# A change to a kernel

A Trainium2 kernel in raw Bass for eight cores. Each change is traced through the code before it is run; then its result is given, and at the end why.

## The inputs

From the reference program:

~~~python
kernel_name = 'mk_dlrm_tower_d1_rec_r8_507c0c'
~~~

The reference program's inputs, by name, type and shape, before any split over the cores:

~~~text
r_dense_x: float32 [2048, 128]
ids: int32 [2048, 26]
tbl_0: float32 [1000, 128]
tbl_1: float32 [1250, 128]
tbl_2: float32 [125000, 128]
tbl_3: float32 [1250, 128]
tbl_4: float32 [1000, 128]
tbl_5: float32 [1250, 128]
tbl_6: float32 [12500, 128]
tbl_7: float32 [1250, 128]
tbl_8: float32 [12500, 128]
tbl_9: float32 [12500, 128]
tbl_10: float32 [12500, 128]
tbl_11: float32 [12500, 128]
tbl_12: float32 [1000, 128]
tbl_13: float32 [1250, 128]
tbl_14: float32 [12500, 128]
tbl_15: float32 [1250, 128]
tbl_16: float32 [1250, 128]
tbl_17: float32 [1000, 128]
tbl_18: float32 [1000, 128]
tbl_19: float32 [12500, 128]
tbl_20: float32 [12500, 128]
tbl_21: float32 [1000, 128]
tbl_22: float32 [1250, 128]
tbl_23: float32 [1250, 128]
tbl_24: float32 [1250, 128]
tbl_25: float32 [1000, 128]
W_top1: float32 [479, 512]
b_top1: float32 [512]
W_top2: float32 [512, 256]
b_top2: float32 [256]
W_top3: float32 [256, 1]
~~~

## The kernel

This version passes the check below.

~~~python
from contextlib import ExitStack
import concourse.bass as bass
from concourse import mybir
F32 = mybir.dt.float32
F32R = mybir.dt.float32r
F16 = mybir.dt.float16
I32 = mybir.dt.int32
ALU = mybir.AluOpType
ACT = mybir.ActivationFunctionType
P = 128
NCORES = 8
NTILE = 2
BLK = NTILE * P
H1, H2 = 512, 256
NH1, NH2 = H1 // P, H2 // P
ROWS = (1000, 1250, 125000, 1250, 1000, 1250, 12500, 1250, 12500, 12500, 12500, 12500, 1000,
        1250, 12500, 1250, 1250, 1000, 1000, 12500, 12500, 1000, 1250, 1250, 1250, 1000)
NF = len(ROWS)
NHOT = 4
HOT = sorted(range(NF), key=lambda f: (ROWS[f], f))[:NHOT]
COLD = [f for f in range(NF) if f not in HOT]
NCOLD = len(COLD)
ORDER = [NF] + COLD + HOT
NEMB = 1 + NCOLD
PITCH = 32
NCH = [-(-ROWS[f] // P) for f in HOT]
CH0 = [sum(NCH[:t]) for t in range(NHOT + 1)]
PAIR = 2
NPAIR_HOT = NHOT // PAIR
assert NHOT % PAIR == 0
NSPLIT = 2
SPLIT_CH = max(NCH)
NPLACE = NPAIR_HOT
PER_BANK = 4
NGROUP = -(-NEMB // PER_BANK)
QUAD = 32
NQ = P // QUAD
SLOT = 64
PER_ZBANK = 512 // SLOT
NZBANK = QUAD // PER_ZBANK
NPART = 2
PART = QUAD // NPART
DOTS = NF
assert 2 * DOTS <= SLOT
NDIRECT = 4
FIRST_DIRECT = NF + 1 - NQ * NDIRECT
NREST = FIRST_DIRECT - 1
assert NREST * NREST <= P
REST, DENSE = NDIRECT, NDIRECT + 1
NSTEP = NDIRECT + 2
REST_FROM = 2
NPAIR = NF * (NF + 1) // 2
def direct_feature(j, k):
    return FIRST_DIRECT + NDIRECT * j + k
EARLY = [("O", 0), ("T", 0, 0), ("O", 1), ("T", 0, 1), ("O", 2), ("T", 0, 2), ("O", 3),
         ("T", 0, 3), ("T", 0, 4), ("T", 0, 5)]
LATE = [("T", 1, g) for g in range(NGROUP)]
FILLS = EARLY + LATE
NEARLY = len(EARLY)
FILL_OF = [FILLS.index(("O", t)) for t in range(NHOT)]
ONES_ROW, SIGN_ROW = NHOT, 32
SPREAD_ROWS = SIGN_ROW + NHOT
assert ONES_ROW < SIGN_ROW
def members(g):
    return range(PER_BANK * g, min(PER_BANK * (g + 1), NEMB))
def cold_members(g):
    return sum(m > 0 for m in members(g))
def pair_tables(j):
    return range(PAIR * j, PAIR * (j + 1))
def hot_runs(j):
    runs, at = [], 0
    for c in range(max(NCH[t] for t in pair_tables(j))):
        ts = [t for t in pair_tables(j) if c < NCH[t]]
        runs.append((c, ts, at))
        at += len(ts)
    return runs
def cols(s):
    return slice(P * s, P * (s + 1))
def last_fill(s):
    return max(n for n, f in enumerate(FILLS) if f[0] == "O" or f[1] == s) + 1
def build(nc, d, cold_tables, hot_tables, out):
    with ExitStack() as ctx:
        def sb(name, shape, dt=F32):
            return ctx.enter_context(nc.sbuf_tensor(name, shape, dt))
        def psum(name):
            return ctx.enter_context(nc.psum_tensor(name, [P, 512], F32))
        def sem(name):
            return ctx.enter_context(nc.semaphore(name))
        ids_lim = sb("ids_lim", [P, NTILE + 2, NCOLD], I32)
        ids_neg = sb("ids_neg", [P, NTILE, NCOLD], I32)
        ids_ok = sb("ids_ok", [P, NTILE, NCOLD], I32)
        hot_lim = sb("hot_lim", [NHOT, BLK + 2], I32)
        hot_ids = sb("hot_ids", [SPREAD_ROWS, BLK], F16)
        spread = sb("spread", [SPREAD_ROWS, NHOT, P], F16)
        behind = sb("behind", [P, NHOT, BLK], F16)
        emb = [sb(f"emb{s}", [P, NEMB, P]) for s in range(NTILE)]
        embT = sb("embT", [P, BLK, PITCH])
        raw = sb("raw", [P, CH0[NHOT], P])
        tab_hi = [sb(f"tab_hi{k}", [P, SPLIT_CH, P], F32R) for k in range(NSPLIT)]
        tab_lo = [sb(f"tab_lo{k}", [P, SPLIT_CH, P], F32R) for k in range(NSPLIT)]
        hot = [sb(f"hot{k}", [P, BLK * max(sum(NCH[t] for t in pair_tables(j)) for j in range(k, NPAIR_HOT, NPLACE))],
                  F32R) for k in range(NPLACE)]
        z = sb("z", [P, NSTEP, BLK])
        rest = sb("rest", [NREST, NREST, P])
        w1_sb = sb("w1_sb", [P, NSTEP, H1])
        w2_sb = sb("w2_sb", [P, NH1, H2])
        w3_sb = sb("w3_sb", [P, NH2])
        b1_sb = sb("b1_sb", [P, NH1])
        b2_sb = sb("b2_sb", [P, NH2])
        ident_sb = sb("ident_sb", [P, P])
        h1 = sb("h1", [P, NH1, BLK])
        h2 = sb("h2", [P, NH2, BLK])
        y = sb("y", [1, BLK])
        tp = [psum(f"tp{k}") for k in range(2)]
        hp = [psum(f"hp{k}") for k in range(2)]
        dots = ctx.enter_context(nc.psum_tensor("dots", [P, QUAD, SLOT], F32))
        zp = [dots[:, PER_ZBANK * k:PER_ZBANK * (k + 1), :].rearrange("p i g -> p (i g)") for k in range(NZBANK)]
        spread_bank = zp + [hp[1]]
        assert NPAIR_HOT <= len(spread_bank)
        def fill_bank(n):
            return (tp + hp)[n % 4] if n < NEARLY else tp[n % 2]
        def layer_bank(s, m):
            return hp[m % 2] if s == 0 else (hp + tp)[m]
        def dot_slots(i0, n):
            return dots[:, i0:i0 + n, 0:2 * DOTS].rearrange("p i (e g) -> p i e g", g=DOTS)
        ids_in = sem("ids_in")
        hot_in = sem("hot_in")
        spread_in = sem("spread_in")
        ident_in = sem("ident_in")
        w1_in = sem("w1_in")
        w2_in = sem("w2_in")
        dense_in = [sem(f"dense_in{s}") for s in range(NTILE)]
        dense_t_in = sem("dense_t_in")
        table_in = [sem(f"table_in{t}") for t in range(NHOT)]
        pad_zero = sem("pad_zero")
        hot_cleared = sem("hot_cleared")
        clamped = sem("clamped")
        hot_clamped = sem("hot_clamped")
        ids_spread = sem("ids_spread")
        behind_ready = sem("behind_ready")
        table_hi = sem("table_hi")
        table_lo = sem("table_lo")
        hot_made = sem("hot_made")
        gathered = [[sem(f"gathered{s}_{g}") for g in range(NGROUP)] for s in range(NTILE)]
        filled = sem("filled")
        emptied = sem("emptied")
        interacted = [sem(f"interacted{s}") for s in range(NTILE)]
        dots_by_vector = [sem(f"dots_by_vector{s}") for s in range(NTILE)]
        dots_by_scalar = [sem(f"dots_by_scalar{s}") for s in range(NTILE)]
        rest_by_vector = [sem(f"rest_by_vector{s}") for s in range(NTILE)]
        rest_by_scalar = [sem(f"rest_by_scalar{s}") for s in range(NTILE)]
        rest_in = [sem(f"rest_in{s}") for s in range(NTILE)]
        h1_full = [sem(f"h1_full{s}") for s in range(NTILE)]
        h1_ready = [sem(f"h1_ready{s}") for s in range(NTILE)]
        h2_full = [sem(f"h2_full{s}") for s in range(NTILE)]
        h2_ready = [sem(f"h2_ready{s}") for s in range(NTILE)]
        y_full = [sem(f"y_full{s}") for s in range(NTILE)]
        y_ready = sem("y_ready")
        stored = sem("stored")
        def hot_chunk(t, c):
            j = t // PAIR
            at = next(at + ts.index(t) for chunk, ts, at in hot_runs(j) if chunk == c)
            return hot[j % NPLACE][:, BLK * at:BLK * (at + 1)]
        def raw_of(t):
            return raw[:, CH0[t]:CH0[t] + NCH[t], :]
        block = ctx.enter_context(nc.Block())
        @block.sync
        def _(sp):
            def load_table(t):
                sp.dma_start(raw_of(t), hot_tables[t].rearrange("(p c) d -> p c d", c=NCH[t])).then_inc(table_in[t], 16)
            def load_dense(s):
                sp.dma_start(emb[s][:, 0, :], d["dense"][cols(s), :]).then_inc(dense_in[s], 16)
            sp.dma_start(ids_lim[:], d["ids_cold"]).then_inc(ids_in, 16)
            sp.dma_start(spread[:], d["spreading"]).then_inc(spread_in, 16)
            load_table(0)
            sp.dma_start(ident_sb[:], d["ident"]).then_inc(ident_in, 16)
            load_table(1)
            load_dense(0)
            for t in range(2, NHOT):
                load_table(t)
            load_dense(1)
            sp.dma_start(w1_sb[:], d["w1"]).then_inc(w1_in, 16)
            sp.dma_start(b1_sb[:], d["b1"]).then_inc(w1_in, 16)
            sp.dma_start(z[:, DENSE, :], d["dense_t"]).then_inc(dense_t_in, 16)
            sp.dma_start(w2_sb[:], d["w2"]).then_inc(w2_in, 16)
            sp.dma_start(b2_sb[:], d["b2"]).then_inc(w2_in, 16)
            sp.dma_start(w3_sb[:], d["w3"]).then_inc(w2_in, 16)
            for s in range(NTILE):
                sp.wait_ge(rest_by_vector[s], NPART)
                sp.wait_ge(rest_by_scalar[s], NPART)
                sp.dma_start(z[0:NREST * NREST, REST, cols(s)], rest[:]).then_inc(rest_in[s], 16)
            sp.wait_ge(y_ready, NTILE)
            sp.dma_start(out, y[:]).then_inc(stored, 16)
            sp.wait_ge(stored, 16)
        @block.gpsimd
        def _(pool):
            nc.gpsimd.memset(embT[:, :, NF + 1:PITCH], 0.0).then_inc(pad_zero, 1)
            pool.wait_ge(clamped, 3)
            for s in range(NTILE):
                for n in range(NCOLD):
                    nc.gpsimd.indirect_dma_start(
                        emb[s][:, 1 + n, :], None, cold_tables[n],
                        bass.IndirectOffsetOnAxis(ids_ok[:, s, n:n + 1], 0),
                    ).then_inc(gathered[s][(1 + n) // PER_BANK], 16)
        def place(copy, s, part, quadrants, rest_done, direct_done):
            for c in quadrants:
                row = QUAD * c + PART * part
                last = copy(rest[:, :, row:row + PART],
                            dot_slots(PART * part, PART)[QUAD * c:QUAD * c + NREST, :, c % 2, 0:NREST
                                                         ].rearrange("a i b -> a b i"))
            last.then_inc(rest_done, 1)
            for c in quadrants:
                row = P * s + QUAD * c + PART * part
                for j in range(NQ):
                    b = direct_feature(j, 0) - 1
                    last = copy(z[QUAD * j:QUAD * (j + 1), 0:NDIRECT, row:row + PART],
                                dot_slots(PART * part, PART)[QUAD * c:QUAD * (c + 1), :, c % 2, b:b + NDIRECT
                                                             ].rearrange("a i b -> a b i"))
            last.then_inc(direct_done, 1)
        @block.scalar
        def _(act):
            act.dma_start(hot_lim[:], d["ids_hot"]).then_inc(hot_in, 16)
            def keep_behind(j):
                act.wait_ge(ids_spread, j + 1)
                nc.scalar.copy(behind[:, PAIR * j:PAIR * (j + 1), :],
                               spread_bank[j][:].rearrange("p (t b) -> p t b", b=BLK)).then_inc(behind_ready, 1)
            def make_high(t):
                act.wait_ge(table_in[t], 16)
                if t >= NSPLIT:
                    act.wait_ge(filled, FILL_OF[t - NSPLIT] + 1)
                nc.scalar.copy(tab_hi[t % NSPLIT][:, 0:NCH[t], :], raw_of(t)).then_inc(table_hi, 1)
            def empty(n):
                act.wait_ge(filled, n + 1)
                bank = fill_bank(n)
                if FILLS[n][0] == "O":
                    nc.scalar.copy(embT[:, :, NEMB + FILLS[n][1]], bank[:, 0:BLK]).then_inc(emptied, 1)
                else:
                    _, s, g = FILLS[n]
                    m = members(g)
                    nc.scalar.copy(embT[:, cols(s), m[0]:m[-1] + 1].rearrange("d b f -> d f b"),
                                   bank[:, 0:P * len(m)].rearrange("d (f b) -> d f b", b=P)).then_inc(emptied, 1)
            def place_dots(s):
                if s > 0:
                    act.wait_ge(rest_in[s - 1], 16)
                for part in range(NPART):
                    act.wait_ge(interacted[s], part + 1)
                    place(nc.scalar.copy, s, part, (2, 3), rest_by_scalar[s], dots_by_scalar[s])
            def relu_first(s, m):
                act.wait_ge(h1_full[s], m + 1)
                nc.scalar.activation(h1[:, m, cols(s)], layer_bank(s, m)[:, 0:P], ACT.Relu, bias=b1_sb[:, m:m + 1]
                                     ).then_inc(h1_ready[s], 1)
            def relu_second(s):
                for n in range(NH2):
                    act.wait_ge(h2_full[s], n + 1)
                    nc.scalar.activation(h2[:, n, cols(s)], zp[n][:, 0:P], ACT.Relu, bias=b2_sb[:, n:n + 1]
                                         ).then_inc(h2_ready[s], 1)
            def output(s):
                act.wait_ge(y_full[s], 1)
                nc.scalar.copy(y[:, cols(s)], zp[2][0:1, 0:P]).then_inc(y_ready, 1)
            for j in range(NPAIR_HOT):
                keep_behind(j)
            rounded = 0
            for n in range(NEARLY):
                while rounded < min(NHOT, NSPLIT) and FILL_OF[rounded] - 1 <= n:
                    make_high(rounded)
                    rounded += 1
                empty(n)
                if rounded >= NSPLIT and rounded < NHOT and n >= FILL_OF[rounded - NSPLIT]:
                    make_high(rounded)
                    rounded += 1
            place_dots(0)
            act.wait_ge(w1_in, 32)
            empty(NEARLY)
            for m in range(NH1):
                relu_first(0, m)
            act.wait_ge(w2_in, 48)
            relu_second(0)
            empty(NEARLY + 1)
            output(0)
            for n in range(NEARLY + 2, len(FILLS)):
                empty(n)
            place_dots(1)
            for m in range(NH1):
                relu_first(1, m)
            relu_second(1)
            output(1)
        @block.vector
        def _(dve):
            nc.vector.memset(hot_ids[:], 1.0).then_inc(hot_cleared, 1)
            dve.wait_ge(ids_in, 16)
            ids_raw = ids_lim[:, 0:NTILE, :]
            rows, top = (ids_lim[:, NTILE + k:NTILE + k + 1, :].broadcast_to([P, NTILE, NCOLD]) for k in range(2))
            nc.vector.scalar_tensor_tensor(out=ids_neg[:], in0=ids_raw, scalar=0, in1=rows,
                                           op0=ALU.is_lt, op1=ALU.mult).then_inc(clamped, 1)
            dve.wait_ge(clamped, 1)
            nc.vector.tensor_tensor(ids_neg[:], ids_raw, ids_neg[:], ALU.add).then_inc(clamped, 1)
            dve.wait_ge(clamped, 2)
            nc.vector.scalar_tensor_tensor(out=ids_ok[:], in0=ids_neg[:], scalar=0, in1=top,
                                           op0=ALU.max, op1=ALU.min).then_inc(clamped, 1)
            dve.wait_ge(hot_in, 16)
            dve.wait_ge(hot_cleared, 1)
            hot_raw, hot_least, hot_top = hot_lim[:, 0:BLK], hot_lim[:, BLK:BLK + 1], hot_lim[:, BLK + 1:BLK + 2]
            nc.vector.tensor_scalar(hot_ids[0:NHOT, :], hot_raw, hot_least, hot_top, ALU.max, ALU.min)
            nc.vector.tensor_scalar(hot_ids[SIGN_ROW:SPREAD_ROWS, :], hot_raw, 0, None, ALU.is_lt
                                    ).then_inc(hot_clamped, 1)
            def make_hot(j):
                dve.wait_ge(behind_ready, j + 1)
                for c, ts, at in hot_runs(j):
                    last = nc.vector.tensor_scalar(
                        hot[j % NPLACE][:, BLK * at:BLK * (at + len(ts))].rearrange("p (t b) -> p t b", b=BLK),
                        behind[:, ts[0]:ts[-1] + 1, :], float(c), None, ALU.is_equal)
                last.then_inc(hot_made, 1)
            def make_low(t):
                dve.wait_ge(table_hi, t + 1)
                if t >= NSPLIT:
                    dve.wait_ge(filled, FILL_OF[t - NSPLIT] + 1)
                half = NCH[t] // 2
                for c in (slice(0, half), slice(half, NCH[t])):
                    last = nc.vector.tensor_tensor(tab_lo[t % NSPLIT][:, c, :], raw_of(t)[:, c, :],
                                                   tab_hi[t % NSPLIT][:, c, :].bitcast(F32), ALU.subtract)
                last.then_inc(table_lo, 1)
            for j in range(NPAIR_HOT):
                make_hot(j)
                for t in pair_tables(j):
                    make_low(t)
            for s in range(NTILE):
                if s > 0:
                    dve.wait_ge(rest_in[s - 1], 16)
                for part in range(NPART):
                    dve.wait_ge(interacted[s], part + 1)
                    place(nc.vector.tensor_copy, s, part, (0, 1), rest_by_vector[s], dots_by_vector[s])
        @block.tensor
        def _(pe):
            pe.wait_ge(spread_in, 16)
            pe.wait_ge(hot_clamped, 1)
            for t in range(NHOT):
                j, k = divmod(t, PAIR)
                last = nc.tensor.matmul(spread_bank[j][:, BLK * k:BLK * (k + 1)], spread[:, t, :], hot_ids[:],
                                        start=True, stop=True)
                if k == PAIR - 1:
                    last.then_inc(ids_spread, 1)
            def fill(n):
                bank = fill_bank(n)
                if FILLS[n][0] == "O":
                    t = FILLS[n][1]
                    pe.wait_ge(hot_made, t // PAIR + 1)
                    pe.wait_ge(table_lo, t + 1)
                else:
                    _, s, g = FILLS[n]
                    pe.wait_ge(gathered[s][g], 16 * cold_members(g))
                    if g == 0:
                        pe.wait_ge(dense_in[s], 16)
                before = [e for e in range(n) if fill_bank(e) is bank]
                if before:
                    pe.wait_ge(emptied, before[-1] + 1)
                if FILLS[n][0] == "O":
                    for c in range(NCH[t]):
                        nc.tensor.matmul(bank[:, 0:BLK], tab_hi[t % NSPLIT][:, c, :], hot_chunk(t, c),
                                         start=(c == 0), stop=False)
                        last = nc.tensor.matmul(bank[:, 0:BLK], tab_lo[t % NSPLIT][:, c, :], hot_chunk(t, c),
                                                start=False, stop=(c == NCH[t] - 1))
                else:
                    for k, m in enumerate(members(g)):
                        last = nc.tensor.transpose(bank[:, P * k:P * (k + 1)], emb[s][:, m, :], ident_sb[:])
                last.then_inc(filled, 1)
            def interact(s):
                pe.wait_ge(emptied, last_fill(s))
                for i in range(QUAD):
                    for h in range(2):
                        b = P * s + 2 * QUAD * h + 2 * i
                        last = nc.tensor.matmul(
                            dot_slots(i, 1)[2 * QUAD * h:2 * QUAD * (h + 1), 0, :, :],
                            embT[:, b:b + 2, :].rearrange("d e f -> d (e f)"), embT[:, b:b + 2, 1:NF + 1],
                            start=True, stop=True)
                    if i % PART == PART - 1:
                        last.then_inc(interacted[s], 1)
            def layer_part(s, m, k):
                rows = NREST * NREST if k == REST else P
                return nc.tensor.matmul(layer_bank(s, m)[:, 0:P], w1_sb[0:rows, k, P * m:P * (m + 1)],
                                        z[0:rows, k, cols(s)], start=(k == DENSE), stop=(k == REST))
            def first_layer(s, m):
                for k in range(NDIRECT):
                    layer_part(s, m, k)
            def second_layer(s):
                for m in range(NH1):
                    pe.wait_ge(h1_ready[s], m + 1)
                    for n in range(NH2):
                        last = nc.tensor.matmul(zp[n][:, 0:P], w2_sb[:, m, P * n:P * (n + 1)], h1[:, m, cols(s)],
                                                start=(m == 0), stop=(m == NH1 - 1))
                        if m == NH1 - 1:
                            last.then_inc(h2_full[s], 1)
            def output(s):
                pe.wait_ge(h2_ready[s], NH2)
                for n in range(NH2):
                    last = nc.tensor.matmul(zp[2][0:1, 0:P], w3_sb[:, n:n + 1], h2[:, n, cols(s)],
                                            start=(n == 0), stop=(n == NH2 - 1))
                last.then_inc(y_full[s], 1)
            pe.wait_ge(ident_in, 16)
            for n in range(NEARLY):
                if n == 3:
                    pe.wait_ge(behind_ready, NPAIR_HOT)
                fill(n)
            pe.wait_ge(pad_zero, 1)
            interact(0)
            fill(NEARLY)
            pe.wait_ge(w1_in, 32)
            pe.wait_ge(dense_t_in, 16)
            pe.wait_ge(dots_by_vector[0], NPART)
            pe.wait_ge(dots_by_scalar[0], NPART)
            for m in range(NH1):
                if m >= 2:
                    pe.wait_ge(h1_ready[0], m - 1)
                layer_part(0, m, DENSE)
                first_layer(0, m)
                if m == 0:
                    pe.wait_ge(rest_in[0], 16)
                layer_part(0, m, REST).then_inc(h1_full[0], 1)
            pe.wait_ge(w2_in, 48)
            second_layer(0)
            fill(NEARLY + 1)
            output(0)
            for n in range(NEARLY + 2, len(FILLS)):
                fill(n)
            pe.wait_ge(y_ready, 1)
            interact(1)
            for m in range(NH1):
                layer_part(1, m, DENSE)
            pe.wait_ge(dots_by_vector[1], NPART)
            pe.wait_ge(dots_by_scalar[1], NPART)
            for m in range(NH1):
                first_layer(1, m)
                if m < REST_FROM:
                    continue
                if m == REST_FROM:
                    pe.wait_ge(rest_in[1], 16)
                for done in range(0 if m == REST_FROM else m, m + 1):
                    layer_part(1, done, REST).then_inc(h1_full[1], 1)
            second_layer(1)
            output(1)
def pair_row(f, g):
    return f * (2 * NF + 1 - f) // 2 + g - f - 1
def kernel(**inputs):
    import numpy as np
    import concourse.bacc as bacc
    from concourse.bass_utils import run_bass_kernel_spmd
    ids = np.asarray(inputs["ids"])
    dense = np.asarray(inputs["r_dense_x"])
    batch = ids.shape[0]
    assert batch == NCORES * BLK
    w1 = np.asarray(inputs["W_top1"])
    w1_laid = np.zeros((NSTEP, P, H1), w1.dtype)
    for j in range(NQ):
        for k in range(NDIRECT):
            b = direct_feature(j, k)
            for a in range(b):
                w1_laid[k, QUAD * j + a] = w1[pair_row(*sorted((ORDER[a], ORDER[b])))]
    for b in range(1, NREST + 1):
        for a in range(b):
            w1_laid[REST, NREST * a + b - 1] = w1[pair_row(*sorted((ORDER[a], ORDER[b])))]
    w1_laid[DENSE] = w1[NPAIR:]
    spread = np.zeros((SPREAD_ROWS, NHOT, P), np.float16)
    for t in range(NHOT):
        spread[t, t] = 1
        spread[ONES_ROW, t] = -NCH[t] * np.arange(P)
        spread[SIGN_ROW + t, t] = ROWS[HOT[t]]
    limit = np.broadcast_to(np.array([[ROWS[f] for f in COLD], [ROWS[f] - 1 for f in COLD]], np.int32), (P, 2, NCOLD))
    hot_limit = np.array([[-ROWS[f], ROWS[f] - 1] for f in HOT], np.int32)
    same = {
        "w1": np.ascontiguousarray(w1_laid.transpose(1, 0, 2)),
        "b1": np.ascontiguousarray(np.asarray(inputs["b_top1"]).reshape(NH1, P).T),
        "w2": np.ascontiguousarray(np.asarray(inputs["W_top2"]).reshape(NH1, P, H2).transpose(1, 0, 2)),
        "b2": np.ascontiguousarray(np.asarray(inputs["b_top2"]).reshape(NH2, P).T),
        "w3": np.ascontiguousarray(np.asarray(inputs["W_top3"]).reshape(NH2, P).T),
        "ident": np.eye(P, dtype=np.float32),
        "spreading": spread,
    }
    for f in COLD:
        same[f"tbl_{f}"] = np.ascontiguousarray(inputs[f"tbl_{f}"])
    for t, f in enumerate(HOT):
        padded = np.zeros((P * NCH[t], P), np.float32)
        padded[:ROWS[f]] = inputs[f"tbl_{f}"]
        same[f"tbl_{f}"] = padded
    in_maps = []
    for core in range(NCORES):
        mine = slice(BLK * core, BLK * (core + 1))
        cold = ids[mine][:, COLD].reshape(NTILE, P, NCOLD).transpose(1, 0, 2)
        in_maps.append({
            "ids_cold": np.ascontiguousarray(np.concatenate([cold, limit], axis=1)),
            "ids_hot": np.ascontiguousarray(np.concatenate([ids[mine][:, HOT].T, hot_limit], axis=1)),
            "dense": np.ascontiguousarray(dense[mine]),
            "dense_t": np.ascontiguousarray(dense[mine].reshape(NTILE, 2, QUAD, 2, P).transpose(4, 0, 1, 3, 2)
                                            .reshape(P, BLK)),
            **same,
        })
    nc = bacc.Bacc("TRN2", target_bir_lowering=False, num_devices=NCORES)
    d = {name: nc.dram_tensor(name, a.shape, mybir.dt.from_np(a.dtype), kind="ExternalInput").ap()
         for name, a in in_maps[0].items()}
    out = nc.dram_tensor("out", (1, BLK), F32, kind="ExternalOutput").ap()
    build(nc, d, [d[f"tbl_{f}"] for f in COLD], [d[f"tbl_{f}"] for f in HOT], out)
    r = run_bass_kernel_spmd(nc, in_maps, core_ids=list(range(NCORES)))
    outs = [r.results[core]["out"].reshape(NTILE, 2, 2, QUAD).transpose(0, 1, 3, 2) for core in range(NCORES)]
    return np.concatenate([o.reshape(BLK, 1) for o in outs], axis=0)
~~~

## The check

Each version is built for the chip and then run in the instruction-level simulator with its race detector on. The run must end, and the outputs must be finite and agree with the reference within bounds. A version can fail by a data race, a semaphore race, a deadlock, NaN or inf, wrong values, a read of memory that it has not written, or a refusal by the build. The simulator fills memory that was never written with NaN and refuses most reads of bytes that still belong to an earlier tile. The race detector takes semaphore waits and drains, with what follows from them, as order. Queue order serves between TensorE's matmuls and transposes, except in the row-tile case below; on another engine it does not order a compute instruction's write after an earlier compute instruction's read, whatever the distance. It also counts as data races, when nothing orders them, two engines on one PSUM bank and 32-partition quadrant, reads included; two matmuls from different row tiles of one tiling mode into one bank and quadrant; and two Pool instructions in which different Q7 cores both read or both write the same 16 partitions, the cores being counted from each operand's start partition. A wait on an engine's compute instruction covers its earlier compute instructions. Most reads of SBUF or PSUM bytes last written under another tensor's name are refused, padding included.

## Change 1, to the kernel above

~~~diff
--- before.py
+++ after.py
@@ -16,23 +16,25 @@
 ROWS = (1000, 1250, 125000, 1250, 1000, 1250, 12500, 1250, 12500, 12500, 12500, 12500, 1000,
         1250, 12500, 1250, 1250, 1000, 1000, 12500, 12500, 1000, 1250, 1250, 1250, 1000)
 NF = len(ROWS)
-NHOT = 4
+NHOT = 10
 HOT = sorted(range(NF), key=lambda f: (ROWS[f], f))[:NHOT]
 COLD = [f for f in range(NF) if f not in HOT]
 NCOLD = len(COLD)
 ORDER = [NF] + COLD + HOT
-NEMB = 1 + NCOLD
 PITCH = 32
 NCH = [-(-ROWS[f] // P) for f in HOT]
 CH0 = [sum(NCH[:t]) for t in range(NHOT + 1)]
+LOADS = [[0], [1], [2, 3, 4], [5, 6, 7], [8, 9]]
+LOAD_OF = {t: n for n, ts in enumerate(LOADS) for t in ts}
 PAIR = 2
 NPAIR_HOT = NHOT // PAIR
 assert NHOT % PAIR == 0
-NSPLIT = 2
+NSPLIT = 3
 SPLIT_CH = max(NCH)
-NPLACE = NPAIR_HOT
+NPLACE = 2
 PER_BANK = 4
-NGROUP = -(-NEMB // PER_BANK)
+NGROUP = NCOLD // PER_BANK
+assert NCOLD % PER_BANK == 0
 QUAD = 32
 NQ = P // QUAD
 SLOT = 64
@@ -48,13 +50,12 @@
 assert NREST * NREST <= P
 REST, DENSE = NDIRECT, NDIRECT + 1
 NSTEP = NDIRECT + 2
-REST_FROM = 2
 NPAIR = NF * (NF + 1) // 2
 def direct_feature(j, k):
     return FIRST_DIRECT + NDIRECT * j + k
-EARLY = [("O", 0), ("T", 0, 0), ("O", 1), ("T", 0, 1), ("O", 2), ("T", 0, 2), ("O", 3),
-         ("T", 0, 3), ("T", 0, 4), ("T", 0, 5)]
-LATE = [("T", 1, g) for g in range(NGROUP)]
+EARLY = [("O", 0), ("O", 1), ("T", 0, 0), ("O", 2), ("T", 0, 1), ("O", 3), ("T", 0, 2), ("O", 4), ("O", 5),
+         ("T", 0, 3), ("O", 6), ("T", 1, 0), ("O", 7), ("T", 1, 1), ("O", 8), ("O", 9)]
+LATE = [("T", 1, 2), ("T", 1, 3)]
 FILLS = EARLY + LATE
 NEARLY = len(EARLY)
 FILL_OF = [FILLS.index(("O", t)) for t in range(NHOT)]
@@ -62,9 +63,7 @@
 SPREAD_ROWS = SIGN_ROW + NHOT
 assert ONES_ROW < SIGN_ROW
 def members(g):
-    return range(PER_BANK * g, min(PER_BANK * (g + 1), NEMB))
-def cold_members(g):
-    return sum(m > 0 for m in members(g))
+    return range(PER_BANK * g, PER_BANK * (g + 1))
 def pair_tables(j):
     return range(PAIR * j, PAIR * (j + 1))
 def hot_runs(j):
@@ -76,9 +75,18 @@
     return runs
 def cols(s):
     return slice(P * s, P * (s + 1))
+def laid_out(**widths):
+    at, parts = 0, {}
+    for name, width in widths.items():
+        parts[name] = slice(at, at + width)
+        at += width
+    return parts, at
+EARLY_PARTS, EARLY_WIDTH = laid_out(ident=P, dense_t=BLK)
+WEIGHT_PARTS, WEIGHT_WIDTH = laid_out(w1=NSTEP * H1 - H1, w2=NH1 * H2, w3=NH2, b1=NH1, b2=NH2, w1_dense=H1)
+SPREAD_PARTS, SPREAD_WIDTH = laid_out(ids=BLK + 2, weights=NHOT * P // 2)
 def last_fill(s):
     return max(n for n, f in enumerate(FILLS) if f[0] == "O" or f[1] == s) + 1
-def build(nc, d, cold_tables, hot_tables, out):
+def build(nc, d, cold_tables, out):
     with ExitStack() as ctx:
         def sb(name, shape, dt=F32):
             return ctx.enter_context(nc.sbuf_tensor(name, shape, dt))
@@ -89,25 +97,27 @@
         ids_lim = sb("ids_lim", [P, NTILE + 2, NCOLD], I32)
         ids_neg = sb("ids_neg", [P, NTILE, NCOLD], I32)
         ids_ok = sb("ids_ok", [P, NTILE, NCOLD], I32)
-        hot_lim = sb("hot_lim", [NHOT, BLK + 2], I32)
+        hot_load = sb("hot_load_sb", [SPREAD_ROWS, SPREAD_WIDTH], I32)
+        hot_lim = hot_load[0:NHOT, SPREAD_PARTS["ids"]]
+        spread = hot_load[:, SPREAD_PARTS["weights"]].bitcast(F16).rearrange("r (t p) -> r t p", p=P)
         hot_ids = sb("hot_ids", [SPREAD_ROWS, BLK], F16)
-        spread = sb("spread", [SPREAD_ROWS, NHOT, P], F16)
         behind = sb("behind", [P, NHOT, BLK], F16)
-        emb = [sb(f"emb{s}", [P, NEMB, P]) for s in range(NTILE)]
+        emb = [sb(f"emb{s}", [P, NCOLD, P]) for s in range(NTILE)]
         embT = sb("embT", [P, BLK, PITCH])
         raw = sb("raw", [P, CH0[NHOT], P])
         tab_hi = [sb(f"tab_hi{k}", [P, SPLIT_CH, P], F32R) for k in range(NSPLIT)]
         tab_lo = [sb(f"tab_lo{k}", [P, SPLIT_CH, P], F32R) for k in range(NSPLIT)]
         hot = [sb(f"hot{k}", [P, BLK * max(sum(NCH[t] for t in pair_tables(j)) for j in range(k, NPAIR_HOT, NPLACE))],
                   F32R) for k in range(NPLACE)]
-        z = sb("z", [P, NSTEP, BLK])
-        rest = sb("rest", [NREST, NREST, P])
-        w1_sb = sb("w1_sb", [P, NSTEP, H1])
-        w2_sb = sb("w2_sb", [P, NH1, H2])
-        w3_sb = sb("w3_sb", [P, NH2])
-        b1_sb = sb("b1_sb", [P, NH1])
-        b2_sb = sb("b2_sb", [P, NH2])
-        ident_sb = sb("ident_sb", [P, P])
+        rest = [emb[s][0:NREST, 0:NREST, :] for s in range(NTILE)]
+        early_sb = sb("early_sb", [P, EARLY_WIDTH])
+        ident_sb, dense_t = (early_sb[:, EARLY_PARTS[name]] for name in ("ident", "dense_t"))
+        z = sb("z", [P, DENSE, BLK])
+        weights_sb = sb("weights_sb", [P, WEIGHT_WIDTH])
+        w1_sb, w2_sb, w3_sb, b1_sb, b2_sb, w1_dense = (weights_sb[:, WEIGHT_PARTS[name]] for name in
+                                                       ("w1", "w2", "w3", "b1", "b2", "w1_dense"))
+        w1_sb = w1_sb.rearrange("p (k h) -> p k h", h=H1)
+        w2_sb = w2_sb.rearrange("p (m h) -> p m h", h=H2)
         h1 = sb("h1", [P, NH1, BLK])
         h2 = sb("h2", [P, NH2, BLK])
         y = sb("y", [1, BLK])
@@ -120,18 +130,19 @@
         def fill_bank(n):
             return (tp + hp)[n % 4] if n < NEARLY else tp[n % 2]
         def layer_bank(s, m):
-            return hp[m % 2] if s == 0 else (hp + tp)[m]
+            return hp[s][:, P * m:P * (m + 1)]
+        def second_bank(s, n):
+            return tp[s][:, P * n:P * (n + 1)]
+        def out_bank(s):
+            return tp[s][0:1, P * NH2:P * (NH2 + 1)]
         def dot_slots(i0, n):
             return dots[:, i0:i0 + n, 0:2 * DOTS].rearrange("p i (e g) -> p i e g", g=DOTS)
         ids_in = sem("ids_in")
         hot_in = sem("hot_in")
-        spread_in = sem("spread_in")
-        ident_in = sem("ident_in")
-        w1_in = sem("w1_in")
-        w2_in = sem("w2_in")
-        dense_in = [sem(f"dense_in{s}") for s in range(NTILE)]
-        dense_t_in = sem("dense_t_in")
-        table_in = [sem(f"table_in{t}") for t in range(NHOT)]
+        early_in = sem("early_in")
+        weights_in = sem("weights_in")
+        tables_in = [sem(f"tables_in{n}") for n in range(len(LOADS))]
+        dense_put = sem("dense_put")
         pad_zero = sem("pad_zero")
         hot_cleared = sem("hot_cleared")
         clamped = sem("clamped")
@@ -162,33 +173,24 @@
             at = next(at + ts.index(t) for chunk, ts, at in hot_runs(j) if chunk == c)
             return hot[j % NPLACE][:, BLK * at:BLK * (at + 1)]
         def raw_of(t):
-            return raw[:, CH0[t]:CH0[t] + NCH[t], :]
+            return raw[:, CH0[t]:CH0[t + 1], :]
         block = ctx.enter_context(nc.Block())
         @block.sync
         def _(sp):
-            def load_table(t):
-                sp.dma_start(raw_of(t), hot_tables[t].rearrange("(p c) d -> p c d", c=NCH[t])).then_inc(table_in[t], 16)
-            def load_dense(s):
-                sp.dma_start(emb[s][:, 0, :], d["dense"][cols(s), :]).then_inc(dense_in[s], 16)
+            def load_tables(n):
+                chunks = slice(CH0[LOADS[n][0]], CH0[LOADS[n][-1] + 1])
+                sp.dma_start(raw[:, chunks, :], d["hot_tables"][:, chunks, :]).then_inc(tables_in[n], 16)
             sp.dma_start(ids_lim[:], d["ids_cold"]).then_inc(ids_in, 16)
-            sp.dma_start(spread[:], d["spreading"]).then_inc(spread_in, 16)
-            load_table(0)
-            sp.dma_start(ident_sb[:], d["ident"]).then_inc(ident_in, 16)
-            load_table(1)
-            load_dense(0)
-            for t in range(2, NHOT):
-                load_table(t)
-            load_dense(1)
-            sp.dma_start(w1_sb[:], d["w1"]).then_inc(w1_in, 16)
-            sp.dma_start(b1_sb[:], d["b1"]).then_inc(w1_in, 16)
-            sp.dma_start(z[:, DENSE, :], d["dense_t"]).then_inc(dense_t_in, 16)
-            sp.dma_start(w2_sb[:], d["w2"]).then_inc(w2_in, 16)
-            sp.dma_start(b2_sb[:], d["b2"]).then_inc(w2_in, 16)
-            sp.dma_start(w3_sb[:], d["w3"]).then_inc(w2_in, 16)
+            load_tables(0)
+            load_tables(1)
+            sp.dma_start(early_sb[:], d["early"]).then_inc(early_in, 16)
+            for n in range(2, len(LOADS)):
+                load_tables(n)
+            sp.dma_start(weights_sb[:], d["weights"]).then_inc(weights_in, 16)
             for s in range(NTILE):
                 sp.wait_ge(rest_by_vector[s], NPART)
                 sp.wait_ge(rest_by_scalar[s], NPART)
-                sp.dma_start(z[0:NREST * NREST, REST, cols(s)], rest[:]).then_inc(rest_in[s], 16)
+                sp.dma_start(z[0:NREST * NREST, REST, cols(s)], rest[s]).then_inc(rest_in[s], 16)
             sp.wait_ge(y_ready, NTILE)
             sp.dma_start(out, y[:]).then_inc(stored, 16)
             sp.wait_ge(stored, 16)
@@ -199,13 +201,13 @@
             for s in range(NTILE):
                 for n in range(NCOLD):
                     nc.gpsimd.indirect_dma_start(
-                        emb[s][:, 1 + n, :], None, cold_tables[n],
+                        emb[s][:, n, :], None, cold_tables[n],
                         bass.IndirectOffsetOnAxis(ids_ok[:, s, n:n + 1], 0),
-                    ).then_inc(gathered[s][(1 + n) // PER_BANK], 16)
+                    ).then_inc(gathered[s][n // PER_BANK], 16)
         def place(copy, s, part, quadrants, rest_done, direct_done):
             for c in quadrants:
                 row = QUAD * c + PART * part
-                last = copy(rest[:, :, row:row + PART],
+                last = copy(rest[s][:, :, row:row + PART],
                             dot_slots(PART * part, PART)[QUAD * c:QUAD * c + NREST, :, c % 2, 0:NREST
                                                          ].rearrange("a i b -> a b i"))
             last.then_inc(rest_done, 1)
@@ -219,13 +221,13 @@
             last.then_inc(direct_done, 1)
         @block.scalar
         def _(act):
-            act.dma_start(hot_lim[:], d["ids_hot"]).then_inc(hot_in, 16)
+            act.dma_start(hot_load[:], d["hot_load"]).then_inc(hot_in, 16)
             def keep_behind(j):
                 act.wait_ge(ids_spread, j + 1)
                 nc.scalar.copy(behind[:, PAIR * j:PAIR * (j + 1), :],
                                spread_bank[j][:].rearrange("p (t b) -> p t b", b=BLK)).then_inc(behind_ready, 1)
             def make_high(t):
-                act.wait_ge(table_in[t], 16)
+                act.wait_ge(tables_in[LOAD_OF[t]], 16)
                 if t >= NSPLIT:
                     act.wait_ge(filled, FILL_OF[t - NSPLIT] + 1)
                 nc.scalar.copy(tab_hi[t % NSPLIT][:, 0:NCH[t], :], raw_of(t)).then_inc(table_hi, 1)
@@ -233,30 +235,27 @@
                 act.wait_ge(filled, n + 1)
                 bank = fill_bank(n)
                 if FILLS[n][0] == "O":
-                    nc.scalar.copy(embT[:, :, NEMB + FILLS[n][1]], bank[:, 0:BLK]).then_inc(emptied, 1)
+                    nc.scalar.copy(embT[:, :, 1 + NCOLD + FILLS[n][1]], bank[:, 0:BLK]).then_inc(emptied, 1)
                 else:
                     _, s, g = FILLS[n]
                     m = members(g)
-                    nc.scalar.copy(embT[:, cols(s), m[0]:m[-1] + 1].rearrange("d b f -> d f b"),
+                    nc.scalar.copy(embT[:, cols(s), 1 + m[0]:2 + m[-1]].rearrange("d b f -> d f b"),
                                    bank[:, 0:P * len(m)].rearrange("d (f b) -> d f b", b=P)).then_inc(emptied, 1)
-            def place_dots(s):
-                if s > 0:
-                    act.wait_ge(rest_in[s - 1], 16)
-                for part in range(NPART):
-                    act.wait_ge(interacted[s], part + 1)
-                    place(nc.scalar.copy, s, part, (2, 3), rest_by_scalar[s], dots_by_scalar[s])
+            def place_dots(s, part):
+                act.wait_ge(interacted[s], part + 1)
+                place(nc.scalar.copy, s, part, (2, 3), rest_by_scalar[s], dots_by_scalar[s])
             def relu_first(s, m):
                 act.wait_ge(h1_full[s], m + 1)
-                nc.scalar.activation(h1[:, m, cols(s)], layer_bank(s, m)[:, 0:P], ACT.Relu, bias=b1_sb[:, m:m + 1]
+                nc.scalar.activation(h1[:, m, cols(s)], layer_bank(s, m), ACT.Relu, bias=b1_sb[:, m:m + 1]
                                      ).then_inc(h1_ready[s], 1)
             def relu_second(s):
                 for n in range(NH2):
                     act.wait_ge(h2_full[s], n + 1)
-                    nc.scalar.activation(h2[:, n, cols(s)], zp[n][:, 0:P], ACT.Relu, bias=b2_sb[:, n:n + 1]
+                    nc.scalar.activation(h2[:, n, cols(s)], second_bank(s, n), ACT.Relu, bias=b2_sb[:, n:n + 1]
                                          ).then_inc(h2_ready[s], 1)
             def output(s):
                 act.wait_ge(y_full[s], 1)
-                nc.scalar.copy(y[:, cols(s)], zp[2][0:1, 0:P]).then_inc(y_ready, 1)
+                nc.scalar.copy(y[:, cols(s)], out_bank(s)).then_inc(y_ready, 1)
             for j in range(NPAIR_HOT):
                 keep_behind(j)
             rounded = 0
@@ -268,20 +267,20 @@
                 if rounded >= NSPLIT and rounded < NHOT and n >= FILL_OF[rounded - NSPLIT]:
                     make_high(rounded)
                     rounded += 1
-            place_dots(0)
-            act.wait_ge(w1_in, 32)
-            empty(NEARLY)
+            for part in range(NPART):
+                place_dots(0, part)
+            for n in range(NEARLY, len(FILLS)):
+                empty(n)
+            for part in range(NPART):
+                place_dots(1, part)
+            act.wait_ge(weights_in, 16)
             for m in range(NH1):
                 relu_first(0, m)
-            act.wait_ge(w2_in, 48)
-            relu_second(0)
-            empty(NEARLY + 1)
-            output(0)
-            for n in range(NEARLY + 2, len(FILLS)):
-                empty(n)
-            place_dots(1)
             for m in range(NH1):
                 relu_first(1, m)
+                if m == 1:
+                    relu_second(0)
+            output(0)
             relu_second(1)
             output(1)
         @block.vector
@@ -305,6 +304,8 @@
                                     ).then_inc(hot_clamped, 1)
             def make_hot(j):
                 dve.wait_ge(behind_ready, j + 1)
+                if j >= NPLACE:
+                    dve.wait_ge(filled, FILL_OF[PAIR * (j - NPLACE) + PAIR - 1] + 1)
                 for c, ts, at in hot_runs(j):
                     last = nc.vector.tensor_scalar(
                         hot[j % NPLACE][:, BLK * at:BLK * (at + len(ts))].rearrange("p (t b) -> p t b", b=BLK),
@@ -321,17 +322,21 @@
                 last.then_inc(table_lo, 1)
             for j in range(NPAIR_HOT):
                 make_hot(j)
+                if j == 1:
+                    dve.wait_ge(early_in, 16)
+                    for s in range(NTILE):
+                        nc.vector.tensor_copy(embT[:, cols(s), 0].rearrange("d (h i e) -> d h e i", h=2, e=2),
+                                              dense_t[:, cols(s)].rearrange("d (h e i) -> d h e i", h=2, e=2)
+                                              ).then_inc(dense_put, 1)
                 for t in pair_tables(j):
                     make_low(t)
             for s in range(NTILE):
-                if s > 0:
-                    dve.wait_ge(rest_in[s - 1], 16)
                 for part in range(NPART):
                     dve.wait_ge(interacted[s], part + 1)
                     place(nc.vector.tensor_copy, s, part, (0, 1), rest_by_vector[s], dots_by_vector[s])
         @block.tensor
         def _(pe):
-            pe.wait_ge(spread_in, 16)
+            pe.wait_ge(hot_in, 16)
             pe.wait_ge(hot_clamped, 1)
             for t in range(NHOT):
                 j, k = divmod(t, PAIR)
@@ -347,9 +352,7 @@
                     pe.wait_ge(table_lo, t + 1)
                 else:
                     _, s, g = FILLS[n]
-                    pe.wait_ge(gathered[s][g], 16 * cold_members(g))
-                    if g == 0:
-                        pe.wait_ge(dense_in[s], 16)
+                    pe.wait_ge(gathered[s][g], 16 * PER_BANK)
                 before = [e for e in range(n) if fill_bank(e) is bank]
                 if before:
                     pe.wait_ge(emptied, before[-1] + 1)
@@ -361,80 +364,68 @@
                                                 start=False, stop=(c == NCH[t] - 1))
                 else:
                     for k, m in enumerate(members(g)):
-                        last = nc.tensor.transpose(bank[:, P * k:P * (k + 1)], emb[s][:, m, :], ident_sb[:])
+                        last = nc.tensor.transpose(bank[:, P * k:P * (k + 1)], emb[s][:, m, :], ident_sb)
                 last.then_inc(filled, 1)
-            def interact(s):
-                pe.wait_ge(emptied, last_fill(s))
-                for i in range(QUAD):
+            def interact(s, part):
+                if part == 0:
+                    pe.wait_ge(emptied, last_fill(s))
+                    pe.wait_ge(dense_put, s + 1)
+                if s > 0:
+                    pe.wait_ge(dots_by_vector[s - 1], part + 1)
+                    pe.wait_ge(dots_by_scalar[s - 1], part + 1)
+                for i in range(PART * part, PART * (part + 1)):
                     for h in range(2):
                         b = P * s + 2 * QUAD * h + 2 * i
                         last = nc.tensor.matmul(
                             dot_slots(i, 1)[2 * QUAD * h:2 * QUAD * (h + 1), 0, :, :],
                             embT[:, b:b + 2, :].rearrange("d e f -> d (e f)"), embT[:, b:b + 2, 1:NF + 1],
                             start=True, stop=True)
-                    if i % PART == PART - 1:
-                        last.then_inc(interacted[s], 1)
-            def layer_part(s, m, k):
-                rows = NREST * NREST if k == REST else P
-                return nc.tensor.matmul(layer_bank(s, m)[:, 0:P], w1_sb[0:rows, k, P * m:P * (m + 1)],
-                                        z[0:rows, k, cols(s)], start=(k == DENSE), stop=(k == REST))
+                last.then_inc(interacted[s], 1)
             def first_layer(s, m):
+                columns = slice(P * m, P * (m + 1))
+                nc.tensor.matmul(layer_bank(s, m), w1_dense[:, columns], dense_t[:, cols(s)], start=True, stop=False)
                 for k in range(NDIRECT):
-                    layer_part(s, m, k)
+                    nc.tensor.matmul(layer_bank(s, m), w1_sb[:, k, columns], z[:, k, cols(s)],
+                                     start=False, stop=False)
+                pe.wait_ge(rest_in[s], 16)
+                nc.tensor.matmul(layer_bank(s, m), w1_sb[0:NREST * NREST, REST, columns],
+                                 z[0:NREST * NREST, REST, cols(s)], start=False, stop=True).then_inc(h1_full[s], 1)
             def second_layer(s):
-                for m in range(NH1):
-                    pe.wait_ge(h1_ready[s], m + 1)
-                    for n in range(NH2):
-                        last = nc.tensor.matmul(zp[n][:, 0:P], w2_sb[:, m, P * n:P * (n + 1)], h1[:, m, cols(s)],
+                for n in range(NH2):
+                    for m in range(NH1):
+                        pe.wait_ge(h1_ready[s], m + 1)
+                        last = nc.tensor.matmul(second_bank(s, n), w2_sb[:, m, P * n:P * (n + 1)], h1[:, m, cols(s)],
                                                 start=(m == 0), stop=(m == NH1 - 1))
-                        if m == NH1 - 1:
-                            last.then_inc(h2_full[s], 1)
+                    last.then_inc(h2_full[s], 1)
             def output(s):
                 pe.wait_ge(h2_ready[s], NH2)
                 for n in range(NH2):
-                    last = nc.tensor.matmul(zp[2][0:1, 0:P], w3_sb[:, n:n + 1], h2[:, n, cols(s)],
+                    last = nc.tensor.matmul(out_bank(s), w3_sb[:, n:n + 1], h2[:, n, cols(s)],
                                             start=(n == 0), stop=(n == NH2 - 1))
                 last.then_inc(y_full[s], 1)
-            pe.wait_ge(ident_in, 16)
+            pe.wait_ge(early_in, 16)
             for n in range(NEARLY):
                 if n == 3:
                     pe.wait_ge(behind_ready, NPAIR_HOT)
                 fill(n)
             pe.wait_ge(pad_zero, 1)
-            interact(0)
-            fill(NEARLY)
-            pe.wait_ge(w1_in, 32)
-            pe.wait_ge(dense_t_in, 16)
-            pe.wait_ge(dots_by_vector[0], NPART)
-            pe.wait_ge(dots_by_scalar[0], NPART)
+            for part in range(NPART):
+                interact(0, part)
+            for n in range(NEARLY, len(FILLS)):
+                fill(n)
+            for part in range(NPART):
+                interact(1, part)
+            pe.wait_ge(weights_in, 16)
             for m in range(NH1):
-                if m >= 2:
-                    pe.wait_ge(h1_ready[0], m - 1)
-                layer_part(0, m, DENSE)
                 first_layer(0, m)
-                if m == 0:
-                    pe.wait_ge(rest_in[0], 16)
-                layer_part(0, m, REST).then_inc(h1_full[0], 1)
-            pe.wait_ge(w2_in, 48)
-            second_layer(0)
-            fill(NEARLY + 1)
-            output(0)
-            for n in range(NEARLY + 2, len(FILLS)):
-                fill(n)
-            pe.wait_ge(y_ready, 1)
-            interact(1)
-            for m in range(NH1):
-                layer_part(1, m, DENSE)
             pe.wait_ge(dots_by_vector[1], NPART)
             pe.wait_ge(dots_by_scalar[1], NPART)
-            for m in range(NH1):
-                first_layer(1, m)
-                if m < REST_FROM:
-                    continue
-                if m == REST_FROM:
-                    pe.wait_ge(rest_in[1], 16)
-                for done in range(0 if m == REST_FROM else m, m + 1):
-                    layer_part(1, done, REST).then_inc(h1_full[1], 1)
+            first_layer(1, 0)
+            first_layer(1, 1)
+            second_layer(0)
+            first_layer(1, 2)
+            output(0)
+            first_layer(1, 3)
             second_layer(1)
             output(1)
 def pair_row(f, g):
@@ -448,7 +439,7 @@
     batch = ids.shape[0]
     assert batch == NCORES * BLK
     w1 = np.asarray(inputs["W_top1"])
-    w1_laid = np.zeros((NSTEP, P, H1), w1.dtype)
+    w1_laid = np.zeros((DENSE, P, H1), w1.dtype)
     for j in range(NQ):
         for k in range(NDIRECT):
             b = direct_feature(j, k)
@@ -457,7 +448,6 @@
     for b in range(1, NREST + 1):
         for a in range(b):
             w1_laid[REST, NREST * a + b - 1] = w1[pair_row(*sorted((ORDER[a], ORDER[b])))]
-    w1_laid[DENSE] = w1[NPAIR:]
     spread = np.zeros((SPREAD_ROWS, NHOT, P), np.float16)
     for t in range(NHOT):
         spread[t, t] = 1
@@ -465,38 +455,47 @@
         spread[SIGN_ROW + t, t] = ROWS[HOT[t]]
     limit = np.broadcast_to(np.array([[ROWS[f] for f in COLD], [ROWS[f] - 1 for f in COLD]], np.int32), (P, 2, NCOLD))
     hot_limit = np.array([[-ROWS[f], ROWS[f] - 1] for f in HOT], np.int32)
+    def whole(parts, width, **arrays):
+        laid = np.zeros((P, width), np.float32)
+        for name, part in parts.items():
+            if name in arrays:
+                laid[:, part] = arrays[name]
+        return laid
+    hot_tables = np.zeros((P, CH0[NHOT], P), np.float32)
+    for t, f in enumerate(HOT):
+        padded = np.zeros((P * NCH[t], P), np.float32)
+        padded[:ROWS[f]] = inputs[f"tbl_{f}"]
+        hot_tables[:, CH0[t]:CH0[t + 1]] = padded.reshape(P, NCH[t], P)
     same = {
-        "w1": np.ascontiguousarray(w1_laid.transpose(1, 0, 2)),
-        "b1": np.ascontiguousarray(np.asarray(inputs["b_top1"]).reshape(NH1, P).T),
-        "w2": np.ascontiguousarray(np.asarray(inputs["W_top2"]).reshape(NH1, P, H2).transpose(1, 0, 2)),
-        "b2": np.ascontiguousarray(np.asarray(inputs["b_top2"]).reshape(NH2, P).T),
-        "w3": np.ascontiguousarray(np.asarray(inputs["W_top3"]).reshape(NH2, P).T),
-        "ident": np.eye(P, dtype=np.float32),
-        "spreading": spread,
+        "hot_tables": hot_tables,
+        "weights": whole(
+            WEIGHT_PARTS, WEIGHT_WIDTH,
+            w1=w1_laid.transpose(1, 0, 2).reshape(P, -1), w1_dense=w1[NPAIR:],
+            w2=np.asarray(inputs["W_top2"]).reshape(NH1, P, H2).transpose(1, 0, 2).reshape(P, -1),
+            w3=np.asarray(inputs["W_top3"]).reshape(NH2, P).T,
+            b1=np.asarray(inputs["b_top1"]).reshape(NH1, P).T, b2=np.asarray(inputs["b_top2"]).reshape(NH2, P).T),
     }
     for f in COLD:
         same[f"tbl_{f}"] = np.ascontiguousarray(inputs[f"tbl_{f}"])
-    for t, f in enumerate(HOT):
-        padded = np.zeros((P * NCH[t], P), np.float32)
-        padded[:ROWS[f]] = inputs[f"tbl_{f}"]
-        same[f"tbl_{f}"] = padded
     in_maps = []
     for core in range(NCORES):
         mine = slice(BLK * core, BLK * (core + 1))
         cold = ids[mine][:, COLD].reshape(NTILE, P, NCOLD).transpose(1, 0, 2)
+        hot_load = np.zeros((SPREAD_ROWS, SPREAD_WIDTH), np.int32)
+        hot_load[0:NHOT, SPREAD_PARTS["ids"]] = np.concatenate([ids[mine][:, HOT].T, hot_limit], axis=1)
+        hot_load[:, SPREAD_PARTS["weights"]] = spread.reshape(SPREAD_ROWS, -1).view(np.int32)
+        dense_t = dense[mine].reshape(NTILE, 2, QUAD, 2, P).transpose(4, 0, 1, 3, 2).reshape(P, BLK)
         in_maps.append({
             "ids_cold": np.ascontiguousarray(np.concatenate([cold, limit], axis=1)),
-            "ids_hot": np.ascontiguousarray(np.concatenate([ids[mine][:, HOT].T, hot_limit], axis=1)),
-            "dense": np.ascontiguousarray(dense[mine]),
-            "dense_t": np.ascontiguousarray(dense[mine].reshape(NTILE, 2, QUAD, 2, P).transpose(4, 0, 1, 3, 2)
-                                            .reshape(P, BLK)),
+            "hot_load": hot_load,
+            "early": whole(EARLY_PARTS, EARLY_WIDTH, ident=np.eye(P), dense_t=dense_t),
             **same,
         })
     nc = bacc.Bacc("TRN2", target_bir_lowering=False, num_devices=NCORES)
     d = {name: nc.dram_tensor(name, a.shape, mybir.dt.from_np(a.dtype), kind="ExternalInput").ap()
          for name, a in in_maps[0].items()}
     out = nc.dram_tensor("out", (1, BLK), F32, kind="ExternalOutput").ap()
-    build(nc, d, [d[f"tbl_{f}"] for f in COLD], [d[f"tbl_{f}"] for f in HOT], out)
+    build(nc, d, [d[f"tbl_{f}"] for f in COLD], out)
     r = run_bass_kernel_spmd(nc, in_maps, core_ids=list(range(NCORES)))
     outs = [r.results[core]["out"].reshape(NTILE, 2, 2, QUAD).transpose(0, 1, 3, 2) for core in range(NCORES)]
     return np.concatenate([o.reshape(BLK, 1) for o in outs], axis=0)
~~~

### Trace

1. The hunks in order.
 - Constants: `NHOT` 4→10, `NSPLIT` 2→3, `NPLACE = 2`, `NGROUP = NCOLD // PER_BANK`; new `LOADS`, `EARLY`, `LATE`.
 - `laid_out` packs the inputs; `early_sb`, `weights_sb` and `hot_load` replace separate tensors.
 - `emb` loses the dense slot, `rest` becomes a view of `emb[s]`, `z` drops DENSE.
 - PSUM: `layer_bank` is `hp[s][:, P*m:P*(m+1)]`; `second_bank` and `out_bank` lie in `tp[s]`.
 - Semaphores: `early_in`, `weights_in`, `tables_in`, `dense_put` replace the old load semaphores.
 - SP, Pool, ACT, DVE and PE: grouped loads, shifted slots, new tile order, `interact(s, part)`, new layer order.
 - Host: packed arrays.

2. Sizes. HOT holds seven tables of 1000 rows and three of 1250, so `NCH` is 8 seven times and 10 three times, and `CH0[10] = 86`. `NCOLD = 16`, `NGROUP = 4`. SBUF bytes per partition: ids 512, hot_load 3592, hot_ids 512, behind 5120, emb 16384, embT 32768, raw 44032, tab_hi and tab_lo 30720, hot 20480+18432, early 1536, z 5120, weights 16424, h1 4096, h2 2048, y 1024. The total is 202800, against about 208 KiB usable. It fits.

3. Spreading. `SPREAD_ROWS = 42`, `ONES_ROW = 10`. `hot_load` is [42, 898] int32; columns 258..897 bitcast to 1280 fp16 values, which is 10×128. Row 10 holds at most 1270 in magnitude and ids reach 1250 in magnitude, all exact in fp16. The DMA writes all 42 rows under this tensor's name, and PE waits `hot_in` and `hot_clamped`. Five pairs use four zp banks and `hp[1]`. Does a fill hit `hp[1]` too soon? It is first used at n=3, behind `pe.wait_ge(behind_ready, NPAIR_HOT)`. That closes it.

4. Fills and rounding. `FILL_OF` is 0,1,3,5,7,8,10,12,14,15. ACT: high(0) and high(1) before empty(0); high(2) before empty(2), high(3) after it; high(4) after empty(3), high(5) after empty(4), high(6) after empty(5), high(7) after empty(7), high(8) after empty(8), high(9) after empty(10). Each comes before ACT waits for the fill that needs it: O6 is fill 10, O9 is fill 15. `tab_hi[t % 3]` is rewritten after `filled >= FILL_OF[t-3]+1`, and that fill waited `table_lo`, so DVE's read of it is covered too. No cycle appears.

5. `hot` reuse. make_hot(2) waits `filled >= 2` (O1 done), make_hot(3) waits 6 (O3), make_hot(4) waits 9 (O5). Pair 3 needs 18 chunks in `hot1`, which has 18; pair 4 needs 20 in `hot0`, which has 20. The `filled` wait in `make_hot` closes this.

6. Loads. `LOADS` covers tables 0..9 once. `hot_tables[:, CH0[t]:CH0[t+1]] = padded.reshape(P, NCH[t], P)` keeps row p*NCH+c at partition p, chunk c. `tables_in[LOAD_OF[t]]` receives one increment of 16. Each `gathered[s][g]` receives 4×16, matching `16 * PER_BANK`.

7. Does the dense feature reach embT in the right order? `dense_t` columns run (h, e, i), while embT batch order is 64h+2i+e. The copy reads `"d (h e i) -> d h e i"` and writes `"d (h i e) -> d h e i"`, so each value goes to its batch column. It follows `early_in`, and PE waits `dense_put >= s + 1`. Slot 0, cold slots 1..16, hot slots 17..26 and padding 27..31 cover all 32.

8. `rest[s]` as a view of `emb[s]`: can a write meet a transpose or a gather? `place` follows `interacted[s]`; PE reached that point after all fills of tile s, which waited the gathers. The name is unchanged. The two tiles have separate areas, so the removed `rest_in[s - 1]` waits guard nothing now. SP still waits both rest semaphores for `NPART`.

9. Dots reuse. Part 0 covers slots 0..15 (banks 0 and 1), part 1 banks 2 and 3. `interact(1, part)` waits `dots_by_vector[0]` and `dots_by_scalar[0]` at part+1, and each engine's direct copies follow its rest copies. So PE never writes a bank still being read; DVE reads quadrants 0,1 while ACT reads 2,3. Before layer one, interact(1, 0) waited `emptied >= 18`, so hp and tp are free of fill readers.

10. First layer, tile 0. Bank of m=0: `hp[0][:, 0:128]`; m=1: `hp[0][:, 128:256]`; m=3: `hp[0][:, 384:512]`. All four groups sit in one 2 KiB bank and span all 128 partitions. PE runs `for m in range(NH1): first_layer(0, m)`. Its only internal wait is `pe.wait_ge(rest_in[s], 16)`, met once for m=0 and already true afterwards. Group 0 ends with `.then_inc(h1_full[0], 1)`.

11. ACT runs `relu_first(0, 0)` behind `act.wait_ge(h1_full[s], m + 1)`, that is ≥1, and reads `hp[0][:, 0:128]`. Is PE's group 1 ordered with that read? The wait puts group 0 before the read and says nothing of group 1. In the other direction PE would have to wait on `h1_ready[0]`. The old `if m >= 2: pe.wait_ge(h1_ready[0], m - 1)` went with the hunk, and so did the alternation `hp[m % 2]`. The first `h1_ready[0]` wait now stands in `second_layer(0)`, after all of tile 0's groups. So PE's writes of groups 1, 2 and 3 and ACT's read of group 0 share bank `hp[0]` and all four quadrants with nothing between them. The Trainium skill's PSUM page says the hazard is per bank and quadrant and that disjoint columns still collide. The suspicion stands.

12. Could ACT's earlier work order it? ACT enters relu_first after `place_dots(1, 1)` and `weights_in`. Those put PE's interact(1, 1) before ACT's read, but PE never waits for anything that follows that read. `dots_by_scalar[1]` is waited only after the tile 0 loop and precedes the relu. No edge exists.

13. The same shape recurs. first_layer(1, 1) writes `hp[1]` while relu_first(1, 0) may read it. In `second_layer(0)`, n=0 increments `h2_full` and n=1 continues in `tp[0]`, its `h1_ready` waits already met, while relu_second reads n=0 from `tp[0]`. `output` waits `h2_ready >= NH2`, so `out_bank` is safe. Accumulation itself is sound: each group finishes before the next start in that bank, and clearing bits leaves finished data alone.

14. Is there a deadlock in the tail? PE: layers (1,0), (1,1), second(0), (1,2), output(0), (1,3), second(1). ACT: relu (0,0..3), (1,0), (1,1), second(0), (1,2), (1,3), output(0). Each wait has a producer that is reached earlier. Packed weights match: w1 has 5×512 columns, and `w1_dense` is rows 351 onward.

15. Weighing. Loads, views, slot reuse and counts close. The fault is the missing order between PE writing the next column group and ACT reading the previous one in one PSUM bank, first in `hp[0]` at m=1 against relu_first(0, 0). It lacks an edge on every schedule, and no earlier fault was found. The forecast is a data race by PSUM bank conflict.

Verdict before the run: it fails with a data race (chance of passing: 4 in 100).

### Result

The version failed with a data race.

~~~text
PsumBankConflict: PSUM bank conflict (core 0): Activation READ(hp0) and the earlier PE WRITE(hp0) both use PSUM bank 2, partitions 0-31, and nothing orders them: the earlier instruction is PE instruction #358 and engine Activation is only synchronized with PE instructions through #348.
Prior Instruction I-884 :  PE Matmult out=[dt.float32@hp0_set+256:[[512, 128], [1, 128]]] in=[dt.float32@z_set+512:[[1280, 128], [1, 128]], dt.float32@weights_sb_set+1280:[[4104, 128], [1, 128]]] start_tensor_calc=False stop_tensor_calc=False tile_size=(128, 128) tile_position=(0, 0) 
Current Instruction I-291 : ACT Activation wait:S[h1_full0]>=1 out=[dt.float32@h1_set:[[1024, 128], [1, 128]]] in=[dt.float32@hp0_set:[[512, 128], [1, 128]], dt.float32@weights_sb_set+3586:[[4104, 128], [1, 1]], 1, 0] func=ActivationFunctionType.Relu  update:S[h1_ready0]++1
~~~

## Trying a fix

Steps 10 and 11 found this. ACT I-291 is `relu_first(0, 0)`, ordered only through PE #348; PE #358, I-884, writes `hp0+256`, group m=2, k=2. ACT must wait for the whole bank's groups. Step 13's `hp[1]` and `tp[s]` need the same, with `relu_second(0)` moved earlier.

~~~diff
--- before.py
+++ after.py
@@ -246,10 +246,10 @@
                 place(nc.scalar.copy, s, part, (2, 3), rest_by_scalar[s], dots_by_scalar[s])
             def relu_first(s, m):
-                act.wait_ge(h1_full[s], m + 1)
+                act.wait_ge(h1_full[s], NH1)
                 nc.scalar.activation(h1[:, m, cols(s)], layer_bank(s, m), ACT.Relu, bias=b1_sb[:, m:m + 1]
                                      ).then_inc(h1_ready[s], 1)
             def relu_second(s):
                 for n in range(NH2):
-                    act.wait_ge(h2_full[s], n + 1)
+                    act.wait_ge(h2_full[s], NH2)
                     nc.scalar.activation(h2[:, n, cols(s)], second_bank(s, n), ACT.Relu, bias=b2_sb[:, n:n + 1]
                                          ).then_inc(h2_ready[s], 1)
@@ -277,8 +277,7 @@
             for m in range(NH1):
                 relu_first(0, m)
+            relu_second(0)
             for m in range(NH1):
                 relu_first(1, m)
-                if m == 1:
-                    relu_second(0)
             output(0)
             relu_second(1)
~~~

Every group in `hp[s]` or `tp[s]` now precedes ACT's first read there, and `output` still waits `h2_ready`. The new risk is deadlock: PE reaches `first_layer(1, 3)` only after `output(0)`, which needs `relu_second(0)`; that now runs before ACT waits for four counts of `h1_full[1]`. Totals stay 4 and 2, and no space is added. A fault in the tail, hidden so far, is the remaining doubt. Chance of passing: 88 in 100.

The patched version passed the check.

The run shows that it is enough for ACT to wait for all layer groups of a bank before its first relu read there; the wait is not the only cure, since PE could instead wait for each read before it writes the next group. It was not run on a chip. The patch cures the fault and gives up running a relu between the layer groups of its own bank. Neither the `tp[s]` hunk nor the `hp[1]` order was tested alone. "Every group in `hp[s]` or `tp[s]`" is false: `output`'s group in `tp[s]` follows `relu_second`'s reads, behind `h2_ready`.

## Why change 1 failed

The rule, in the Trainium skill's PSUM page, is per bank and quadrant. The change puts all four first-layer groups of a tile in `hp[s]`, and in tile 0 nothing orders PE's later groups with ACT's read of an earlier one. Before the change, tile 0 alternated `hp[m % 2]` and waited on `h1_ready[0]` before reusing a bank; tile 1 had one bank per m. A chip would be harmed whenever the accesses overlap: that page measured PE write with ScalarE read raising `PSUM_COLLISION`, with wrong reads. This kernel on a chip: not run.

The trace in hindsight. The trace's forecast was right. Step 11 decided it, with step 12 excluding any other ordering edge.

Step 2 is false twice: "weights 16424" should be 4104*4 = 16416, and "The total is 202800" should be 202792. Both still fit in about 208 KiB.

Step 12's "PE never waits for anything that follows that read" is too broad: `second_layer(0)` waits on `h1_ready[0]`, but only after groups 1 to 3 are issued, so its conclusion holds for them. Step 15's "first in `hp[0]` at m=1" is right for the first unordered group in the code; the reported pair is a later one.

The result settles the `hp[0]` doubt for tile 0. Step 13's further conflicts, in `hp[1]` and `tp[0]`, are of the same kind by the code, but the message does not report them. The patched version orders both by waiting for `NH1` and `NH2` counts, and its pass shows that the tail also ends with `relu_second(0)` moved ahead of tile 1's relus.

No step rested on left-out lines.

To carry over. When a change packs several matmul groups into column slices of one PSUM bank, check that each reader of a slice is ordered against every other group's writes to that bank in the quadrants it reads: for each such group, either PE waits for the reader before it writes the group, or the reader waits for the group. The conflict is per bank and quadrant.
